# Grouped strided convolution, cluster and mixture gating, filtered leaky-ReLU resampling

A Trainium2 kernel in raw Bass, and a series of changes to it. Each change is traced through the code, then its result is given.

`convolution` walks eight units per batch (two channel blocks by four row bands): the vector engine computes the first `V_ROWS` output rows tap by tap, the tensor engine computes the rest with diagonal weights into PSUM, and the scalar engine copies and stores the band to `conv_dram`. `clusters`, `cluster_means` and `mixture` turn that result into per-channel coefficients in `coef`. `resample` is a software pipeline over 2048 units of two channels, in which the engines run `slot` for several units at different lags. It doubles its `img` and `low` buffers, splits the operands of most of its filter matmuls into high and low parts, and passes every stage to the next through counting semaphores. The split filter tables it uses are written by the vector engine inside `convolution`.

## The inputs

The reference program's inputs, by name, type and shape:

~~~text
x: float32 [8, 512, 128, 128]
L0_conv_w_down: float32 [256, 2, 3, 3]
L0_conv_w_conv: float32 [8, 2]
L0_conv_w_up: float32 [512]
L1_conv_bias: float32 [512]
L1_conv_up_filter: float32 [12]
L1_conv_down_filter: float32 [12]
~~~

## The kernel

This version passes the check below. Parts that the changes do not touch are left out, as marked.

~~~python
from contextlib import ExitStack
import numpy as np
import concourse.bass as bass
from concourse import mybir
ALU = mybir.AluOpType
ACT = mybir.ActivationFunctionType
AX = mybir.AxisListType
F32 = mybir.dt.float32
F32R = mybir.dt.float32r
P = 128
B, CH, H, W = 8, 512, 128, 128
C = CH // 2
CB = C // P
HO, WO = H // 2, W // 2
PX = HO * WO
TAPS = 2 * 3 * 3
K, N = 8, 2
KM_ITERS, EM_ITERS = 10, 10
EPS = 1e-6
FT = 12
UH, UW = 2 * H, 2 * W
SLOPE, GAIN = 0.2, 2.0 ** 0.5
QR = 16
NQ = HO // QR
IN_ROWS = 2 * QR + 1
V_ROWS = 10
T_ROWS = QR - V_ROWS
GR = P // B
G_PX = PX // GR
UNITS = B * CH // 2
GROUPS = UNITS // 2
def constants():
    p = np.arange(P)
    parts = {}
    parts["ident"] = np.eye(P, dtype=np.float32)
    parts["same_batch"] = (p[:, None] // GR == p[None] // GR).astype(np.float32)
    parts["first_of_batch"] = (p[:, None] == GR * (p[None] // GR)).astype(np.float32)
    parts["last_of_batch"] = (p[:, None] == GR * (p[None] // GR) + GR - 1).astype(np.float32)
    picks = np.round(np.linspace(0.0, C - 1.0, K)).astype(np.int64)
    parts["first_points"] = (p[:, None, None] + P * np.arange(CB)[None, :, None] == picks).astype(np.float32).reshape(P, -1)
    parts["number"] = np.broadcast_to(np.arange(K, dtype=np.float32), (P, K))
    parts["before"] = np.broadcast_to((np.arange(K)[None] < np.arange(K)[:, None]).astype(np.float32), (P, K, K)).reshape(P, -1)
    s = np.linspace(0.0, HO - 1.0, H).astype(np.float32)
    i0 = np.floor(s).astype(np.int64)
# ... lines 45 to 53 left out
    parts["lin_pair"] = pair
    t = np.arange(FT)[None, :, None]
    o = np.arange(UH)[None, None]
    parts["up_taps"] = (o - 2 * p[:, None, None] + 5 == t).astype(np.float32).reshape(P, -1)
# ... lines 58 to 65 left out
def build(nc, x, w_down, w_conv, w_up, bias, up_filter, down_filter, consts, out):
    at = constants()[1]
    ctx = ExitStack()
    with ctx:
        def sb(name, shape, dt=F32):
            return ctx.enter_context(nc.sbuf_tensor(name, shape, dt))
        def sem(name):
            return ctx.enter_context(nc.semaphore(name))
        conv_dram = nc.dram_tensor("conv_dram", (B * C, PX), F32, kind="Internal").ap()
        mean_dram = nc.dram_tensor("mean_dram", (B, K, PX), F32, kind="Internal").ap()
        bank = [ctx.enter_context(nc.psum_tensor(f"bank{i}", [P, 512], F32)) for i in range(8)]
# ... lines 77 to 91 left out
        def const(name):
            a, b = at[name]
            return cst[:, a:b]
# ... lines 95 to 97 left out
        taps_loaded = sem("taps_loaded")
        ready = sem("ready")
        def convolution():
            with ExitStack() as own:
                def sb(name, shape, dt=F32):
                    return own.enter_context(nc.sbuf_tensor(name, shape, dt))
                def sem(name):
                    return own.enter_context(nc.semaphore(name))
                taps = sb("taps", [P, 2 * FT * UH])
                tap_w = sb("tap_w", [P, CB, TAPS])
                diag = sb("diag", [P, CB * TAPS, P])
                rows_in = [sb(f"rows_in{i}", [P, 2, IN_ROWS, W]) for i in range(2)]
                conv = [sb(f"conv{i}", [P, QR, WO]) for i in range(2)]
                in_loaded = [sem(f"in_loaded{i}") for i in range(2)]
                conv_stored = [sem(f"conv_stored{i}") for i in range(2)]
                vec_step = sem("vec_step")
                diag_ready = sem("diag_ready")
                v_done = sem("v_done")
                t_done = sem("t_done")
                t_copied = sem("t_copied")
                UB = CB * NQ
                order = [(i, kh, kw) for i in range(2) for kh in (1, 0, 2) for kw in (1, 0, 2)]
                def conv_in(n, i, kh, kw, r0, r1):
                    c0 = (1, 0, 1)[kw]
                    return rows_in[n % 2][:, i, 2 * r0 + kh:2 * (r1 - 1) + kh + 1:2, c0:c0 + 2 * (63 if kw == 0 else 64) - 1:2]
                block = own.enter_context(nc.Block())
                @block.sync
                def _(sp):
                    sp.dma_start(cst[:], consts[:, 0:n_small]).then_inc(small_loaded, 16)
                    with nc.allow_non_contiguous_dma(reason="a few small weights"):
                        sp.dma_start(tap_w[:], w_down.rearrange("(b c) i h w -> c b (i h w)", b=CB)).then_inc(small_loaded, 16)
                    sp.dma_start(up_f[:], up_filter.rearrange("(o t) -> o t", o=1).to_broadcast([P, FT])).then_inc(small_loaded, 16)
                    sp.dma_start(down_f[:], down_filter.rearrange("(o t) -> o t", o=1).to_broadcast([P, FT])).then_inc(small_loaded, 16)
                    sp.dma_start(w_up_all[:], w_up.rearrange("(o t) -> o t", o=1).to_broadcast([P, CH])).then_inc(small_loaded, 16)
                    sp.dma_start(wc_all[:].rearrange("p k n -> p (k n)"), w_conv.rearrange("k n -> (k n)").rearrange("(o t) -> o t", o=1).to_broadcast([P, K * N])).then_inc(small_loaded, 16)
                    for b in range(B):
                        sp.dma_start(bias_all[:, b * CH:(b + 1) * CH], bias.rearrange("(o t) -> o t", o=1).to_broadcast([P, CH])).then_inc(small_loaded, 16)
                    sp.dma_start(taps[:], consts[:, n_small:n_small + 2 * FT * UH]).then_inc(taps_loaded, 16)
                    def load(b, n, wait):
                        cb, q = n // NQ, n % NQ
                        if wait is not None:
                            sp.wait_ge(v_done, wait)
                            sp.wait_ge(t_done, wait)
                        lo = 1 if q == 0 else 0
                        src = x[bass.ds(b, 1)] if not isinstance(b, int) else x[b:b + 1]
                        src = src.rearrange("o (b c i) h w -> (o b) c i h w", b=CB, i=2)[cb]
                        sp.dma_start(rows_in[n % 2][:, :, lo:, :],
                                     src[:, :, 2 * QR * q - 1 + lo:2 * QR * (q + 1), :]).then_inc(in_loaded[n % 2], 16)
                    for n in range(UB):
                        load(0, n, n - 1 if n >= 2 else None)
                    with sp.Fori(1, B) as b:
                        for n in range(UB):
                            load(b, n, UB * b + n - 1)
                @block.vector
                def _(v):
                    v.memset(ones[:], 1.0).then_inc(ready, 1)
                    v.wait_ge(small_loaded, 16 * (6 + B))
                    v.tensor_tensor(diag[:], ident[:, None, :].to_broadcast([P, CB * TAPS, P]),
                                    tap_w[:].rearrange("p b t -> p (b t)")[:, :, None].to_broadcast([P, CB * TAPS, P]),
                                    ALU.mult).then_inc(diag_ready, 1)
                    v.wait_ge(taps_loaded, 16)
                    v.tensor_scalar(up_f[:], up_f[:], 2.0, None, ALU.mult).then_inc(ready, 1)
                    v.wait_ge(ready, 2)
                    n = 2
                    for t in range(FT):
                        for mat, f, k in ((up_t[:], up_f, 0), (down_t[:].rearrange("p j o -> p (j o)"), down_f, 1)):
                            where = taps[:, (k * FT + t) * UH:(k * FT + t + 1) * UH]
                            if t == 0:
                                v.tensor_scalar(mat, where, f[:, t:t + 1], None, ALU.mult).then_inc(ready, 1)
                            else:
                                v.wait_ge(ready, n - 1)
                                v.scalar_tensor_tensor(out=mat, in0=where, scalar=f[:, t:t + 1], in1=mat,
                                                       op0=ALU.mult, op1=ALU.add).then_inc(ready, 1)
                            n += 1
                    v.wait_ge(ready, n)
                    for full, high in ((up_t, up_h), (down_t, down_h)):
                        v.tensor_copy(high[:], full[:]).then_inc(ready, 1)
                    v.wait_ge(ready, n + 2)
                    for full, high, rest in ((up_t, up_h, up_l), (down_t, down_h, down_l)):
                        v.tensor_tensor(rest[:], full[:], high[:].bitcast(F32), ALU.subtract).then_inc(ready, 1)
                    def unit(b, n, first):
                        cb, q = n // NQ, n % NQ
                        v.wait_ge(in_loaded[n % 2], 16 * (n // 2 + 1) if first else (16 * (UB // 2)) * b + 16 * (n // 2 + 1))
                        if not (first and n < 2):
                            v.wait_ge(conv_stored[n % 2], 16 * (n // 2) if first else (16 * (UB // 2)) * b + 16 * (n // 2))
                        for s, (i, kh, kw) in enumerate(order):
                            r0 = 1 if (q == 0 and kh == 0) else 0
                            dst = conv[n % 2][:, r0:V_ROWS, (1 if kw == 0 else 0):]
                            w = tap_w[:, cb, (i * 3 + kh) * 3 + kw:(i * 3 + kh) * 3 + kw + 1]
                            src = conv_in(n, i, kh, kw, r0, V_ROWS)
                            last = s == TAPS - 1
                            if s == 0:
                                ins = v.tensor_scalar(dst, src, w, None, ALU.mult)
                            else:
                                v.wait_ge(vec_step, (TAPS - 1) * n + s if first else (TAPS - 1) * UB * b + ((TAPS - 1) * n + s))
                                ins = v.scalar_tensor_tensor(out=dst, in0=src, scalar=w, in1=dst, op0=ALU.mult, op1=ALU.add)
                            ins.then_inc(v_done if last else vec_step, 1)
                    for n in range(UB):
                        unit(0, n, True)
                    with v.Fori(1, B) as b:
                        for n in range(UB):
                            unit(b, n, False)
                @block.tensor
                def _(pe):
                    pe.wait_ge(diag_ready, 1)
                    def unit(b, n, first):
                        cb = n // NQ
                        pe.wait_ge(in_loaded[n % 2], 16 * (n // 2 + 1) if first else (16 * (UB // 2)) * b + 16 * (n // 2 + 1))
                        if not (first and n < 2):
                            pe.wait_ge(t_copied, n - 1 if first else UB * b + (n - 1))
                        acc = bank[n % 2][:, 0:T_ROWS * WO].rearrange("p (r w) -> p r w", r=T_ROWS)
                        for s, (i, kh, kw) in enumerate(order):
                            mm = pe.matmul(acc[:, :, (1 if kw == 0 else 0):],
                                           diag[:, cb * TAPS + (i * 3 + kh) * 3 + kw, :],
                                           conv_in(n, i, kh, kw, V_ROWS, QR), start=(s == 0), stop=(s == TAPS - 1),
                                           skip_group_check=True)
                        mm.then_inc(t_done, 1)
                    for n in range(UB):
                        unit(0, n, True)
                    with pe.Fori(1, B) as b:
                        for n in range(UB):
                            unit(b, n, False)
                @block.scalar
                def _(act):
                    def unit(b, n, first):
                        cb, q = n // NQ, n % NQ
                        act.wait_ge(t_done, n + 1 if first else UB * b + (n + 1))
                        if not (first and n < 2):
                            act.wait_ge(conv_stored[n % 2], 16 * (n // 2) if first else (16 * (UB // 2)) * b + 16 * (n // 2))
                        nc.scalar.activation(conv[n % 2][:, V_ROWS:, :].rearrange("p r w -> p (r w)"),
                                             bank[n % 2][:, 0:T_ROWS * WO], ACT.Copy).then_inc(t_copied, 1)
                        act.wait_ge(t_copied, n + 1 if first else UB * b + (n + 1))
                        act.wait_ge(v_done, n + 1 if first else UB * b + (n + 1))
                        rows = conv_dram[cb * P:(cb + 1) * P] if first else conv_dram[bass.ds(C * b + cb * P, P)]
                        act.dma_start(rows[:, q * QR * WO:(q + 1) * QR * WO],
                                      conv[n % 2][:].rearrange("p r w -> p (r w)")).then_inc(conv_stored[n % 2], 16)
                    for n in range(UB):
                        unit(0, n, True)
                    with act.Fori(1, B) as b:
                        for n in range(UB):
                            unit(b, n, False)
                    for i in range(2):
                        act.wait_ge(conv_stored[i], 16 * B * UB // 2)
        def clusters(soh, sohn):
            with ExitStack() as own:
                def sb(name, shape, dt=F32):
                    return own.enter_context(nc.sbuf_tensor(name, shape, dt))
                def sem(name):
                    return own.enter_context(nc.semaphore(name))
                NB = PX // P
                xx = sb("xx", [P, CB, PX])
# ... lines 249 to 298 left out
                ITERS = KM_ITERS + 1
                STEPS = 11
                block = own.enter_context(nc.Block())
                @block.sync
                def _(sp):
                    for cb in range(CB):
                        sp.dma_start(xx[:, cb, :], conv_dram[cb * P:(cb + 1) * P]).then_inc(xx_loaded, 16)
                @block.vector
                def _(v):
                    n = 0
                    def chain(ins):
                        nonlocal n
                        n += 1
                        ins.then_inc(step, 1)
                        v.wait_ge(step, n)
                    v.wait_ge(xx_loaded, 16 * CB)
                    v.tensor_reduce(mn[:], xx[:], AX.X, ALU.min).then_inc(step, 1)
                    v.tensor_reduce(mx[:], xx[:], AX.X, ALU.max).then_inc(step, 1)
                    v.wait_ge(step, 2)
                    n = 2
# ... lines 319 to 325 left out
                    for i in range(CB):
                        v.wait_ge(gram_mm, i + 1)
                        chain(v.tensor_copy(gram[:, i, :], bank[i][:, 0:C]))
                        chain(v.tensor_tensor(diag_g[:, i, :], gram[:, i, i * P:(i + 1) * P], ident, ALU.mult))
                    v.tensor_reduce(x2[:], diag_g[:], AX.X, ALU.add).then_inc(w_ready, 1)
                    v.wait_ge(w_ready, 2)
                    xc = bank[2][:, 0:CB * K].rearrange("p (b k) -> p b k", b=CB)
# ... lines 333 to 335 left out
                    with v.Fori(0, ITERS) as r:
                        m = 0
                        def chain_r(ins):
                            nonlocal m
                            m += 1
                            ins.then_inc(step, 1)
                            v.wait_ge(step, r * STEPS + (base + m))
                        v.wait_ge(xc_ready, r + 1)
# ... lines 344 to 366 left out
                        v.wait_ge(step, r * STEPS + (base + m))
                        v.tensor_tensor(wgt[:], wx[:], ohn[:], ALU.add).then_inc(w_ready, 1)
                        assert m == STEPS, m
                    n = base + ITERS * STEPS
                    v.wait_ge(w_ready, ITERS + 2)
                    v.wait_ge(cl_copied, 8)
                    v.tensor_reduce(cl_sum[:], cl[:], AX.X, ALU.add).then_inc(cl_summed, 1)
                    v.wait_ge(cl_summed, 1)
                    v.tensor_scalar(cl_neg[:], cl_sum[:], -1.0 / PX, None, ALU.mult).then_inc(cl_mean, 1)
# ... lines 376 to 397 left out
                def _(pe):
                    for t in range(NB * CB // 4):
                        cb, b0 = t % CB, 4 * (t // CB)
                        pe.wait_ge(xs_ready, cb + 1)
                        if t >= 4:
                            pe.wait_ge(tr_copied, t - 3)
# ... lines 404 to 407 left out
                    for i in range(CB):
# ... lines 409 to 411 left out
                        mm.then_inc(gram_mm, 1)
                    pe.wait_ge(ready, 1)
                    with pe.Fori(0, ITERS) as r:
                        pe.wait_ge(w_ready, r + 2)
# ... lines 416 to 443 left out
                def _(act):
                    for t in range(NB * CB // 4):
                        cb, b0 = t % CB, 4 * (t // CB)
                        act.wait_ge(tr_ready, t + 1)
                        nc.scalar.activation(xs_t[:, b0:b0 + 4, cb * P:(cb + 1) * P],
                                             bank[4 + t % 4][:].rearrange("p (t c) -> p t c", t=4), ACT.Copy).then_inc(tr_copied, 1)
                    for t in range(8):
                        act.wait_ge(cl_mm, t + 1)
                        nc.scalar.activation(cl[:, t * 512:(t + 1) * 512], bank[t % 2][0:K, :], ACT.Copy).then_inc(cl_copied, 1)
                    act.wait_ge(cl_mean, 1)
                    nc.scalar.activation(xs[0:K, 0, :], cl[:], ACT.Square, bias=cl_neg[:, 0:1],
                                         accum_out=spread[:, 0:1]).then_inc(cl_spread, 1)
        def cluster_means(sohn):
            with ExitStack() as own:
                def sb(name, shape, dt=F32):
                    return own.enter_context(nc.sbuf_tensor(name, shape, dt))
                def sem(name):
                    return own.enter_context(nc.semaphore(name))
# ... lines 462 to 467 left out
                T = PX // 512
                block = own.enter_context(nc.Block())
                @block.sync
                def _(sp):
                    for b in range(B):
                        if b >= 2:
                            sp.wait_ge(cm_mm, T * (b - 1))
                        sp.dma_start(xb[b % 2][:], conv_dram[b * C:(b + 1) * C].rearrange("(j c) p -> c j p", j=CB)).then_inc(xb_loaded[b % 2], 16)
                @block.tensor
                def _(pe):
                    for b in range(B):
                        pe.wait_ge(xb_loaded[b % 2], 16 * (b // 2 + 1))
                        for t in range(T):
                            u = b * T + t
                            if u >= 4:
                                pe.wait_ge(cm_copied, u - 3)
                            for j in range(CB):
                                mm = pe.matmul(bank[u % 4][0:K, :], sohn[:, j, :], xb[b % 2][:, j, t * 512:(t + 1) * 512],
                                               start=(j == 0), stop=(j == CB - 1))
                            mm.then_inc(cm_mm, 1)
                @block.scalar
                def _(act):
                    for b in range(B):
                        if b >= 2:
                            act.wait_ge(cm_stored[b % 2], 16 * (b // 2))
                        for t in range(T):
                            u = b * T + t
                            act.wait_ge(cm_mm, u + 1)
                            nc.scalar.activation(cm[b % 2][:, t * 512:(t + 1) * 512], bank[u % 4][0:K, :], ACT.Copy).then_inc(cm_copied, 1)
                        act.wait_ge(cm_copied, T * (b + 1))
                        act.dma_start(mean_dram[b], cm[b % 2][:]).then_inc(cm_stored[b % 2], 16)
                    for i in range(2):
                        act.wait_ge(cm_stored[i], 16 * B // 2)
        def mixture(soh):
            with ExitStack() as own:
                def sb(name, shape, dt=F32):
                    return own.enter_context(nc.sbuf_tensor(name, shape, dt))
                def sem(name):
                    return own.enter_context(nc.semaphore(name))
                NK = N * K
# ... lines 508 to 555 left out
                @block.sync
                def _(sp):
                    for b in range(B):
                        sp.dma_start(data[b * GR:(b + 1) * GR], mean_dram[b].rearrange("k (g p) -> g k p", g=GR)).then_inc(data_loaded, 16)
                @block.vector
                def _(v):
                    n = 0
                    def chain(ins, wait=True):
                        nonlocal n
                        n += 1
                        ins.then_inc(step, 1)
                        if wait:
                            v.wait_ge(step, n)
                    v.wait_ge(data_loaded, 16 * B)
                    chain(v.tensor_tensor(data2[:], data[:], data[:], ALU.mult), False)
                    v.tensor_reduce(sums[:, 0:K], data[:], AX.X, ALU.add).then_inc(moments, 1)
                    v.wait_ge(moments_mm, 1)
                    chain(v.tensor_copy(mu[:], bank[0][:, 0:NK]), False)
                    chain(v.tensor_scalar(mu2[:, 0:K], bank[1][:, 0:K], 1.0 / PX, None, ALU.mult))
                    chain(v.tensor_tensor(scrap[:, 0:K, :], data[:], mu2[:, 0:K, None].to_broadcast([P, K, G_PX]), ALU.subtract))
                    chain(v.tensor_tensor(scrap[:, 0:K, :], scrap[:, 0:K, :], scrap[:, 0:K, :], ALU.mult))
                    v.tensor_reduce(sums[:, K:2 * K], scrap[:, 0:K, :], AX.X, ALU.add).then_inc(moments, 1)
                    v.wait_ge(moments_mm, 2)
                    for i in range(N):
# ... lines 580 to 584 left out
                    PER = 1 + (NK - N) + 3 + N + 4 + 8
                    with v.Fori(0, EM_ITERS) as r:
                        m = 0
                        def chain_r(ins, wait=True):
                            nonlocal m
                            m += 1
                            ins.then_inc(step, 1)
                            if wait:
                                v.wait_ge(step, r * PER + (base + m))
                        chain_r(v.reciprocal(ivar[:], var[:]))
                        for k in range(K):
                            for i in range(N):
# ... lines 597 to 599 left out
                                if k == 0:
                                    v.tensor_scalar(maha[:, i, :], src, s, None, ALU.mult).then_inc(sq_used, 1)
                                else:
                                    v.wait_ge(sq_used if k == 1 else step, r * N + (i + 1) if k == 1 else r * PER + (base + 1 + (k - 2) * N + i + 1))
                                    chain_r(v.scalar_tensor_tensor(out=maha[:, i, :], in0=src, scalar=s, in1=maha[:, i, :],
                                                                   op0=ALU.mult, op1=ALU.add), False)
# ... lines 606 to 617 left out
                        for i in range(N):
                            for src, o in ((data, 0), (data2, NK)):
                                for k in range(K):
                                    v.tensor_tensor_reduce(out=scrap[:, k + K * (i if o == 0 else 1 - i), :],
                                                           in0=src[:, k, :], in1=resp[:, i, :], scale=1.0, scalar=0.0,
                                                           op0=ALU.mult, op1=ALU.add, accum_out=sums[:, o + i * K + k:o + i * K + k + 1]).then_inc(partial, 1)
                                v.wait_ge(partial, r * (4 * K + 1) + (2 * i + (o > 0) + 1) * K)
                        v.tensor_reduce(sums[:, 2 * NK:], resp[:], AX.X, ALU.add).then_inc(partial, 1)
                        v.wait_ge(total, r + 1)
                        chain_r(v.tensor_copy(tot[:], bank[3][:, 0:2 * NK + N]))
# ... lines 628 to 646 left out
                    chain(v.tensor_tensor(box[:], box[:], wc_all[:].rearrange("p k n -> p n k"), ALU.mult))
                    v.tensor_tensor(z[:], box[:, 0, :], box[:, 1, :], ALU.add).then_inc(z_ready, 1)
                    v.wait_ge(e_ready, 1)
                    chain(v.tensor_scalar(y[:], y[:], 1.0, None, ALU.add))
# ... lines 651 to 655 left out
                    for b in range(B):
                        v.wait_ge(gate_mm, b + 1)
                        v.scalar_tensor_tensor(out=coef[:, b * CH:(b + 1) * CH].rearrange("p (c i) -> p c i", i=2),
                                               in0=bank[b % 2][:, 0:C, None].to_broadcast([P, C, 2]), scalar=1.0,
                                               in1=w_up_all[:].rearrange("p (c i) -> p c i", i=2),
                                               op0=ALU.add, op1=ALU.mult).then_inc(gate_used, 1)
                    v.wait_ge(gate_used, B)
                @block.tensor
                def _(pe):
                    pe.wait_ge(data_loaded, 16 * B)
                    pe.matmul(bank[0][:, 0:K], const("first_of_batch"), data[:, :, 0], start=True, stop=True)
                    pe.matmul(bank[0][:, K:NK], const("last_of_batch"), data[:, :, G_PX - 1], start=True, stop=True)
                    pe.wait_ge(moments, 1)
                    pe.matmul(bank[1][:, 0:K], const("same_batch"), sums[:, 0:K], start=True, stop=True).then_inc(moments_mm, 1)
                    pe.wait_ge(moments, 2)
                    pe.matmul(bank[2][:, 0:K], const("same_batch"), sums[:, K:2 * K], start=True, stop=True).then_inc(moments_mm, 1)
                    with pe.Fori(0, EM_ITERS) as r:
                        pe.wait_ge(partial, r * (4 * K + 1) + (4 * K + 1))
                        pe.matmul(bank[3][:, 0:2 * NK + N], const("same_batch"), sums[:], start=True, stop=True).then_inc(total, 1)
                    pe.wait_ge(y_ready, 1)
                    pe.transpose(bank[4][0:K, 0:P], y[:], ident)
                    for j in range(CB):
                        mm = pe.transpose(bank[5][0:K, j * P:(j + 1) * P], soh[:, j, :], ident)
                    mm.then_inc(yt_mm, 1)
                    pe.wait_ge(yb_ready, 1)
                    for b in range(B):
                        if b >= 2:
                            pe.wait_ge(gate_used, b - 1)
                        pe.matmul(bank[b % 2][:, 0:C], y_b[:, b, :], soh_t[:], start=True, stop=True).then_inc(gate_mm, 1)
                @block.scalar
                def _(act):
                    with act.Fori(0, EM_ITERS) as r:
                        act.wait_ge(params, r + 1)
                        nc.scalar.activation(lvar[:], var[:], ACT.Ln).then_inc(logs, 1)
                        nc.scalar.activation(lwts[:], wts[:], ACT.Ln).then_inc(logs, 1)
                        for k in range(K):
                            for i in range(N):
                                nc.scalar.activation(sq[:, i * K + k, :], data[:, k, :], ACT.Square,
                                                     bias=mu_neg[:, i * K + k:i * K + k + 1]).then_inc(squared, 1)
                        act.wait_ge(shifted, r + 1)
                        nc.scalar.activation(resp[:], maha[:], ACT.Exp).then_inc(expd, 1)
                    act.wait_ge(z_ready, 1)
                    nc.scalar.activation(y[:], z[:], ACT.Exp, scale=-1.0).then_inc(e_ready, 1)
        def resample():
            with ExitStack() as own:
                def sb(name, shape, dt=F32):
                    return own.enter_context(nc.sbuf_tensor(name, shape, dt))
                def sem(name):
                    return own.enter_context(nc.semaphore(name))
# ... lines 705 to 741 left out
                FIRST, LAST = -2, UNITS + 2
                LOOP0, LOOP1 = 8, UNITS - 4
                def schedule(eng, slot):
                    for u in range(FIRST, LOOP0):
                        slot(u, 0, u)
                    with eng.Fori(LOOP0 // 4, LOOP1 // 4) as r:
                        for m in range(4):
                            slot(None, r, m)
                    for u in range(LOOP1, LAST + 1):
                        slot(u, 0, u)
                def has(u, lag):
                    return u is None or 0 <= u - lag < UNITS
                def cnt(u, r, m, k, per=1, of=1):
                    if u is not None:
                        return (u + k) // of * per
                    return r * (4 // of * per) + (m + k) // of * per
                block = own.enter_context(nc.Block())
                @block.sync
                def _(sp):
                    def slot(u, r, m):
                        if m % 2 or not has(u, -4):
                            return
                        p = (m // 2) % 2
                        g4 = cnt(u, r, m, 4, per=4, of=2)
                        g2 = cnt(u, r, m, 4, per=2, of=2)
                        used = cnt(u, r, m, 2)
                        if u is None:
                            g4, g2, used = sp.snap(g4), sp.snap(g2), sp.snap(used)
                        if not (u is not None and u < 0):
                            sp.wait_ge(x_summed, used)
                        sp.dma_start(img[p][:], images[:, bass.ds(g4, 4), :] if u is None else images[:, g4:g4 + 4, :]).then_inc(img_loaded[p], 16)
                        sp.dma_start(low[p][:], lows[:, bass.ds(g2, 2), :] if u is None else lows[:, g2:g2 + 2, :]).then_inc(low_loaded[p], 16)
                    slot(-4, 0, -4)
                    schedule(sp, slot)
                @block.gpsimd
                def _(pool):
                    def slot(u, r, m):
                        if m % 2 or not has(u, -2):
                            return
                        p = ((m + 2) // 2) % 2
                        pool.wait_ge(img_loaded[p], cnt(u, r, m, 2 + 4, per=16, of=4))
                        g4 = cnt(u, r, m, 2, per=4, of=2)
                        bg = bias_all[:, bass.ds(g4, 4)] if u is None else bias_all[:, g4:g4 + 4]
                        nc.gpsimd.tensor_tensor(img[p][:], img[p][:], bg[:, :, None].to_broadcast([P, 4, W]), ALU.add).then_inc(biased, 1)
                    schedule(pool, slot)
                @block.tensor
                def _(pe):
                    pe.wait_ge(ready, 2 + 2 * FT + 4)
                    def slot(u, r, m):
                        group = m % 2 == 0 and has(u, -2)
                        p = m % 2
                        if group:
                            q = ((m + 2) // 2) % 2
                            pe.wait_ge(low_loaded[q], cnt(u, r, m, 2 + 4, per=16, of=4))
                            if not (u is not None and u < 0):
                                pe.wait_ge(x_summed, cnt(u, r, m, 2))
                            pe.matmul(bank[0][:, 0:H], low[q][:].rearrange("p c w -> p (c w)"), const("lin")[0:HO],
                                      start=True, stop=True).then_inc(b1_mm, 1)
                        if has(u, 0):
                            pe.wait_ge(x_ready, cnt(u, r, m, 1))
                            if not (u is not None and u < 1):
                                pe.wait_ge(u1_out, cnt(u, r, m, 0))
                            for i in range(2):
                                for k, (a, f) in enumerate(((x_h, up_h), (x_h, up_l), (x_l, up_h))):
                                    mm = pe.matmul(bank[1][:, i * UH:(i + 1) * UH], a[p][:, i, :], f[:], start=(k == 0), stop=(k == 2))
                            mm.then_inc(u1_mm, 1)
                        if has(u, 1):
                            pe.wait_ge(u1_out, cnt(u, r, m, 0))
                            for j in range(2):
                                if not (u is not None and u < 2):
                                    pe.wait_ge(leaky_out, cnt(u, r, m, -1, per=2) + (j - 1))
                                for k, (f, a) in enumerate(((up_h, up1_h), (up_l, up1_h), (up_h, up1_l))):
                                    mm = pe.matmul(bank[2 + j][:], f[:, j * P:(j + 1) * P], a[1 - p][:], start=(k == 0), stop=(k == 2))
                                mm.then_inc(u2_mm, 1)
                        if has(u, 2):
                            pe.wait_ge(leaky_out, cnt(u, r, m, -1, per=2))
                            if not (u is not None and u < 3):
                                pe.wait_ge(d1_out, cnt(u, r, m, -2))
                            for k in range(2):
# ... lines 821 to 826 left out
                        if has(u, 3):
                            pe.wait_ge(d1_out, cnt(u, r, m, -2))
                            if not (u is not None and u < 4):
                                pe.wait_ge(res_ready, cnt(u, r, m, -3))
                            for k in range(2):
                                for i, (f, a) in enumerate(((down_h, dn1_h), (down_l, dn1_h), (down_h, dn1_l))):
                                    mm = pe.matmul(bank[5][:, 0:2 * W], f[:, k, :], a[1 - p][:, k, :],
                                                   start=(k == 0 and i == 0), stop=(k == 1 and i == 2))
# ... lines 835 to 840 left out
                def _(act):
                    def slot(u, r, m):
                        p = m % 2
                        if m % 2 == 0 and has(u, -2):
                            q = ((m + 2) // 2) % 2
                            act.wait_ge(b1_mm, cnt(u, r, m, 4, of=2))
                            nc.scalar.activation(low_v[q][:], bank[0][:, 0:H], ACT.Copy).then_inc(b1_out, 1)
                        if has(u, 0):
                            act.wait_ge(u1_mm, cnt(u, r, m, 1))
                            nc.scalar.activation(up1_h[p][:], bank[1][:], ACT.Copy).then_inc(u1_high, 1)
                        if has(u, 1):
                            for j in range(2):
                                act.wait_ge(u2_mm, cnt(u, r, m, 0, per=2) + (j - 1))
                                if not (u is not None and u < 2):
                                    act.wait_ge(leaky_out, cnt(u, r, m, -1, per=2) + (j - 1))
                                nc.scalar.activation(act_t[j][:].rearrange("p i h -> p (i h)"), bank[2 + j][:], ACT.Copy,
                                                     scale=SLOPE * GAIN).then_inc(slope_out, 1)
                        if has(u, 2):
                            act.wait_ge(d1_mm, cnt(u, r, m, -1))
                            nc.scalar.activation(dn1_h[p][:].rearrange("p k w -> p (k w)"), bank[4][:], ACT.Copy).then_inc(d1_high, 1)
                        if has(u, 3):
                            v = (m - 3) % 4
                            act.wait_ge(d2_mm, cnt(u, r, m, -2))
                            if v % 2 == 0 and not (u is not None and u < 7):
                                act.wait_ge(res_stored[v // 2], cnt(u, r, m, -3, per=16, of=4))
                            nc.scalar.activation(res[v // 2][:, 2 * (v % 2):2 * (v % 2) + 2, :].rearrange("p i w -> p (i w)"),
                                                 bank[5][:, 0:2 * W], ACT.Copy).then_inc(res_ready, 1)
                            if v % 2 == 1:
                                act.wait_ge(res_ready, cnt(u, r, m, -2))
                                g4 = (u - 4) * 2 if u is not None else r * 8 + (m - 4) * 2
                                act.dma_start(results[:, bass.ds(g4, 4), :] if u is None else results[:, g4:g4 + 4, :],
                                              res[v // 2][:]).then_inc(res_stored[v // 2], 16)
                    schedule(act, slot)
                    for i in range(2):
                        act.wait_ge(res_stored[i], 16 * GROUPS // 2)
                @block.vector
                def _(v):
                    def slot(u, r, m):
                        if has(u, -1):
                            n = (m + 1) % 4
                            v.wait_ge(b2_mm, cnt(u, r, m, 3, of=2))
                            v.wait_ge(biased, cnt(u, r, m, 3, of=2))
                            if not (u is not None and u < 1):
                                v.wait_ge(u1_mm, cnt(u, r, m, 0))
                            for i in range(2):
                                c0 = cnt(u, r, m, 1, per=2) + i
                                cf = coef[:, bass.ds(c0, 1)] if u is None else coef[:, c0:c0 + 1]
                                ins = v.scalar_tensor_tensor(out=x_sum[n % 2][:, i, :], in0=bank[0][:, (n % 2) * W:(n % 2 + 1) * W], scalar=cf,
                                                             in1=img[n // 2][:, 2 * (n % 2) + i, :], op0=ALU.mult, op1=ALU.add)
                            ins.then_inc(x_summed, 1)
                        if has(u, 3):
                            v.wait_ge(d1_high, cnt(u, r, m, -2))
                            v.tensor_tensor(dn1_l[1 - m % 2][:].rearrange("p k w -> p (k w)"), bank[4][:],
                                            dn1_h[1 - m % 2][:].rearrange("p k w -> p (k w)").bitcast(F32), ALU.subtract).then_inc(d1_out, 1)
                        if has(u, -1):
                            v.wait_ge(x_summed, cnt(u, r, m, 2))
                            v.tensor_copy(x_h[n % 2][:], x_sum[n % 2][:]).then_inc(x_high, 1)
                        if has(u, 0):
                            v.wait_ge(u1_high, cnt(u, r, m, 1))
                            v.tensor_tensor(up1_l[m % 2][:], bank[1][:], up1_h[m % 2][:].bitcast(F32), ALU.subtract).then_inc(u1_out, 1)
                        if has(u, -1):
                            v.wait_ge(x_high, cnt(u, r, m, 2))
                            v.tensor_tensor(x_l[n % 2][:], x_sum[n % 2][:], x_h[n % 2][:].bitcast(F32), ALU.subtract).then_inc(x_ready, 1)
                        if has(u, 1):
                            for j in range(2):
                                v.wait_ge(slope_out, cnt(u, r, m, 0, per=2) + (j - 1))
                                if not (u is not None and u < 3):
                                    v.wait_ge(d1_mm, cnt(u, r, m, -2))
                                v.scalar_tensor_tensor(out=act_l[1 - m % 2][j][:].rearrange("p i h -> p (i h)"), in0=bank[2 + j][:],
                                                       scalar=GAIN, in1=act_t[j][:].rearrange("p i h -> p (i h)"),
                                                       op0=ALU.mult, op1=ALU.max).then_inc(leaky_out, 1)
                    schedule(v, slot)
        soh = sb("soh", [P, CB, K])
# ... lines 914 to 919 left out
_NAMES = ["x", "L0_conv_w_down", "L0_conv_w_conv", "L0_conv_w_up", "L1_conv_bias", "L1_conv_up_filter", "L1_conv_down_filter"]
def kernel(**inputs):
# ... lines 922 to 925 left out
    for name in _NAMES:
        a = np.ascontiguousarray(inputs[name])
        arrays[f"in_{name}"] = a
        args.append(nc.dram_tensor(f"in_{name}", a.shape, mybir.dt.from_np(a.dtype), kind="ExternalInput").ap())
    a = constants()[0]
    arrays["in_consts"] = a
    args.append(nc.dram_tensor("in_consts", a.shape, F32, kind="ExternalInput").ap())
    out = nc.dram_tensor("out_0", (B, CH, H, W), F32, kind="ExternalOutput").ap()
# ... lines 934 to 937 left out
~~~

## The check

Each version is built for the chip and then run in the instruction-level simulator with its race detector on. The run must end, and the outputs must be finite and agree with the reference within bounds. A version can fail by a data race (a PSUM bank conflict among them), a semaphore race, a deadlock, NaN or inf, wrong values, a read of memory that it has not written, or a refusal by the build. The simulator fills memory that was never written with NaN and refuses most reads of bytes that still belong to an earlier tile.

## Change 1, to the kernel above

~~~diff
--- before.py
+++ after.py
@@ -768,7 +768,7 @@
                         if u is None:
                             g4, g2, used = sp.snap(g4), sp.snap(g2), sp.snap(used)
                         if not (u is not None and u < 0):
-                            sp.wait_ge(x_summed, used)
+                            sp.wait_ge(x_ready, used)
                         sp.dma_start(img[p][:], images[:, bass.ds(g4, 4), :] if u is None else images[:, g4:g4 + 4, :]).then_inc(img_loaded[p], 16)
                         sp.dma_start(low[p][:], lows[:, bass.ds(g2, 2), :] if u is None else lows[:, g2:g2 + 2, :]).then_inc(low_loaded[p], 16)
                     slot(-4, 0, -4)
@@ -786,7 +786,7 @@
                     schedule(pool, slot)
                 @block.tensor
                 def _(pe):
-                    pe.wait_ge(ready, 2 + 2 * FT + 4)
+                    pe.wait_ge(ready, 2 + 2 * FT)
                     def slot(u, r, m):
                         group = m % 2 == 0 and has(u, -2)
                         p = m % 2
~~~

The change makes the sync engine's loads in `resample` wait on `x_ready` instead of `x_summed`, and lowers the tensor engine's opening wait on `ready` by four. Two things are to be checked: whether `x_ready` at `used` implies that the reads of `img[p]` and `low[p]` have finished, and whether `up_h`, `up_l`, `down_h` and `down_l` are complete before the matmuls read them.

At sync slot `u`, `used` is `u + 2`, and `img[p]` and `low[p]` hold units `u` and `u + 1`. The vector engine reads `img` in the `x_sum` op; the copy to `x_h` waits for `x_summed` at `u + 2`, and the `x_l` subtraction that raises `x_ready` to `u + 2` waits for that copy. The matmul reading `low[p]` stands in tensor slot `u - 2`. Ahead of `x_l`, `v.wait_ge(u1_high, cnt(u, r, m, 1))` needs unit `u`'s matmuls from tensor slot `u`, and the Trainium skill's TensorE page has matmuls complete in program order. Both reads are over. The delayed load serves units `u + 4` and `u + 5`, first used in slot `u + 2`, so nothing circles.

Of the filter tables, `ready` at 26 covers only `up_t` and `down_t`; the four split writes are increments 27 to 30. Every matmul on the split tables, however, follows `pe.wait_ge(x_ready, cnt(u, r, m, 1))`, first with value 1. A vector op queued long after those writes raises it, on a queue the skill calls strict FIFO, with the waited `vec_step` chain between. The tables are complete.

Verdict: it passes the check.

Result: the version passed the check.

## Change 2, to the kernel above

~~~diff
--- before.py
+++ after.py
@@ -23,7 +23,8 @@
 QR = 16
 NQ = HO // QR
 IN_ROWS = 2 * QR + 1
-V_ROWS = 10
+V_ROWS = 9
+V_PARTS = ((0, 4), (4, V_ROWS))
 T_ROWS = QR - V_ROWS
 GR = P // B
 G_PX = PX // GR
@@ -136,7 +137,7 @@
                     def load(b, n, wait):
                         cb, q = n // NQ, n % NQ
                         if wait is not None:
-                            sp.wait_ge(v_done, wait)
+                            sp.wait_ge(v_done, wait * 2)
                             sp.wait_ge(t_done, wait)
                         lo = 1 if q == 0 else 0
                         src = x[bass.ds(b, 1)] if not isinstance(b, int) else x[b:b + 1]
@@ -180,18 +181,22 @@
                         v.wait_ge(in_loaded[n % 2], 16 * (n // 2 + 1) if first else (16 * (UB // 2)) * b + 16 * (n // 2 + 1))
                         if not (first and n < 2):
                             v.wait_ge(conv_stored[n % 2], 16 * (n // 2) if first else (16 * (UB // 2)) * b + 16 * (n // 2))
+                        steps = 2 * (TAPS - 1)
                         for s, (i, kh, kw) in enumerate(order):
-                            r0 = 1 if (q == 0 and kh == 0) else 0
-                            dst = conv[n % 2][:, r0:V_ROWS, (1 if kw == 0 else 0):]
-                            w = tap_w[:, cb, (i * 3 + kh) * 3 + kw:(i * 3 + kh) * 3 + kw + 1]
-                            src = conv_in(n, i, kh, kw, r0, V_ROWS)
-                            last = s == TAPS - 1
-                            if s == 0:
-                                ins = v.tensor_scalar(dst, src, w, None, ALU.mult)
-                            else:
-                                v.wait_ge(vec_step, (TAPS - 1) * n + s if first else (TAPS - 1) * UB * b + ((TAPS - 1) * n + s))
-                                ins = v.scalar_tensor_tensor(out=dst, in0=src, scalar=w, in1=dst, op0=ALU.mult, op1=ALU.add)
-                            ins.then_inc(v_done if last else vec_step, 1)
+                            for h, (r0, r1) in enumerate(V_PARTS):
+                                if q == 0 and kh == 0:
+                                    r0 = max(r0, 1)
+                                dst = conv[n % 2][:, r0:r1, (1 if kw == 0 else 0):]
+                                w = tap_w[:, cb, (i * 3 + kh) * 3 + kw:(i * 3 + kh) * 3 + kw + 1]
+                                src = conv_in(n, i, kh, kw, r0, r1)
+                                last = s == TAPS - 1
+                                if s == 0:
+                                    ins = v.tensor_scalar(dst, src, w, None, ALU.mult)
+                                else:
+                                    done = steps * n + 2 * (s - 1) + h + 1
+                                    v.wait_ge(vec_step, done if first else steps * UB * b + done)
+                                    ins = v.scalar_tensor_tensor(out=dst, in0=src, scalar=w, in1=dst, op0=ALU.mult, op1=ALU.add)
+                                ins.then_inc(v_done if last else vec_step, 1)
                     for n in range(UB):
                         unit(0, n, True)
                     with v.Fori(1, B) as b:
@@ -227,7 +232,7 @@
                         nc.scalar.activation(conv[n % 2][:, V_ROWS:, :].rearrange("p r w -> p (r w)"),
                                              bank[n % 2][:, 0:T_ROWS * WO], ACT.Copy).then_inc(t_copied, 1)
                         act.wait_ge(t_copied, n + 1 if first else UB * b + (n + 1))
-                        act.wait_ge(v_done, n + 1 if first else UB * b + (n + 1))
+                        act.wait_ge(v_done, 2 * (n + 1) if first else 2 * UB * b + 2 * (n + 1))
                         rows = conv_dram[cb * P:(cb + 1) * P] if first else conv_dram[bass.ds(C * b + cb * P, P)]
                         act.dma_start(rows[:, q * QR * WO:(q + 1) * QR * WO],
                                       conv[n % 2][:].rearrange("p r w -> p (r w)")).then_inc(conv_stored[n % 2], 16)
~~~

The change gives the vector engine nine convolution rows instead of ten, computes them in two row parts per tap, and rescales the waits on `vec_step` and `v_done`. Two things are to be checked: whether `done` covers the previous tap's write to the same rows of `conv[n % 2]`, and whether each `v_done` wait covers both parts of the unit that it guards.

`TAPS` is 18, so taps 0 to 16 raise `vec_step` twice each: 34 per unit, which is `steps`. Tap `s - 1`, part `h`, is increment `34 * n + 2 * (s - 1) + h + 1`, exactly `done`; the loop adds `34 * UB` per batch. The parts write rows 0 to 3 and 4 to 8 of `conv[n % 2]`, disjoint, and `max(r0, 1)` only trims row 0 of the first. Tap 0 uses `kh = 1`, `kw = 1`, so it initialises every row and column. Each accumulation therefore starts from the finished sum of its own rows.

Tap 17 raises `v_done` once per part, two per unit. The load of unit `n` refills the buffer of unit `n - 2`; `wait` is `n - 1` units, and `wait * 2` counts both parts of each. The store of unit `n` waits for `2 * (n + 1)`, again both parts, plus `2 * UB` per batch.

The tensor side follows `V_ROWS`: seven rows of 64 are 448 fp32 values, within one 512-value bank, and still raise `t_done` once per unit.

Verdict: it passes the check.

Result: the version passed the check.

## Change 3, on top of change 2

~~~diff
--- before.py
+++ after.py
@@ -137,7 +137,7 @@
                     def load(b, n, wait):
                         cb, q = n // NQ, n % NQ
                         if wait is not None:
-                            sp.wait_ge(v_done, wait * 2)
+                            sp.wait_ge(v_done, wait)
                             sp.wait_ge(t_done, wait)
                         lo = 1 if q == 0 else 0
                         src = x[bass.ds(b, 1)] if not isinstance(b, int) else x[b:b + 1]
~~~

The change makes `load` wait for `v_done` to reach `wait` instead of `wait * 2`, while the vector engine still raises it once per row part. Two things are to be checked: whether the `t_done` wait covers the matmul reads of the `rows_in` buffer being reloaded, and whether the `v_done` wait covers both parts' reads of that buffer.

The tensor engine raises `t_done` once per unit, on the last matmul of the 18 taps. For `load(0, 2, 1)` the wait is 1, so unit 0's matmuls have completed, and with them their reads of `rows_in[0]`. This place holds.

The vector engine raises `v_done` twice per unit, because tap 17 is issued once for rows 0 to 3 and once for rows 4 to 8. `sp.wait_ge(v_done, wait)` with `wait` 1 passes on the first of these. The second op still waits for `vec_step` at `2 * 16 + 1 + 1`, 34, and then reads `rows_in[0][:, 1, ...]` at rows 10, 12, 14, 16 and 18, for `kh = 2`.

The load of unit 2 writes all 33 rows of both channels of that same `rows_in[0]`. `t_done` says nothing about the vector engine, and no other wait stands before the DMA. The write and the second part's read are unordered, and the rows can be replaced before tap 17 is applied to them. Later loads lag further: unit 3 needs four increments and waits for two.

Verdict: it fails with a data race.

Result: the version failed with a data race.

~~~text
RaceCondition: Single-core race (core 0)
WRITE(rows_in0) without proper synchronization with prior op READ(rows_in0) which is DVE instruction #67, but this WRITE is only synchronized with DVE instructions through #66. The current op is SDMA packets on HWDGE queue of SP (qSPDynamicHW) engines 0,1,2,3,4,5,6,7,8,9,10,11,12,13,14,15 (#17 on engine 0).
[cut]
~~~

## Change 4, on top of change 2

~~~diff
--- before.py
+++ after.py
@@ -773,7 +773,7 @@
                         if u is None:
                             g4, g2, used = sp.snap(g4), sp.snap(g2), sp.snap(used)
                         if not (u is not None and u < 0):
-                            sp.wait_ge(x_summed, used)
+                            sp.wait_ge(x_ready, used)
                         sp.dma_start(img[p][:], images[:, bass.ds(g4, 4), :] if u is None else images[:, g4:g4 + 4, :]).then_inc(img_loaded[p], 16)
                         sp.dma_start(low[p][:], lows[:, bass.ds(g2, 2), :] if u is None else lows[:, g2:g2 + 2, :]).then_inc(low_loaded[p], 16)
                     slot(-4, 0, -4)
@@ -791,7 +791,7 @@
                     schedule(pool, slot)
                 @block.tensor
                 def _(pe):
-                    pe.wait_ge(ready, 2 + 2 * FT + 4)
+                    pe.wait_ge(ready, 2 + 2 * FT)
                     def slot(u, r, m):
                         group = m % 2 == 0 and has(u, -2)
                         p = m % 2
~~~

The change moves the sync engine's wait in `resample` from `x_summed` to `x_ready`, and shortens the tensor engine's opening wait to `2 + 2 * FT`. Two things are to be checked: whether the writes of `up_h`, `up_l`, `down_h` and `down_l` are ordered before the matmuls that read them, and whether `x_ready` at `used` follows every read of the `img[p]` and `low[p]` being reloaded.

The vector engine writes `up_h` and `down_h` at `ready` increments 27 and 28 and `up_l` and `down_l` at 29 and 30, so a wait for 26 does not cover them. In `resample`, though, each matmul on these tables comes after `pe.wait_ge(x_ready, cnt(u, r, m, 1))`, whose first value is 1. That count comes from an `x_l` subtraction queued behind the table writes and behind all the `vec_step` waits of the two-part convolution. The Trainium skill's TensorE page gives the vector engine a strict FIFO queue, so the tables are written by then. The earlier `low` matmul reads only `low[q]` and `const("lin")`.

At sync slot `u` the buffers hold units `u` and `u + 1`, and `used` is `u + 2`. Raising `x_ready` to that value requires `x_high` and, before it, `x_summed` at `u + 2`: both `img` halves are read. It also follows `u1_high` at `u + 1`, behind matmuls of tensor slot `u`; the `low` read is a matmul of slot `u - 2`, completed earlier. The load waits only on work for units whose loads were issued in earlier sync slots.

Verdict: it passes the check.

Result: the version passed the check.
